# A change to a kernel

A Trainium2 kernel in raw Bass. Each change is traced through the code before it is run; then its result is given, and at the end why.

## The inputs

The reference program's inputs, by name, type and shape:

~~~text
L0_attn_hidden_states: float32 [1, 2048, 1024]
L0_attn_Wq: float32 [1024, 1024]
L0_attn_Wk: float32 [256, 1024]
L0_attn_Wv: float32 [256, 1024]
L0_attn_Wo: float32 [1024, 1024]
L0_ffn_W: float32 [1024, 1024]
L0_ffn_b: float32 [1024]
L0_ffn_A: float32 [1024, 32]
L0_ffn_Bmat: float32 [32, 1024]
L0_ffn_LiMEs: float32 [8, 32]
~~~

## The kernel

This version passes the check below. Parts that the changes do not touch are left out, as marked.

~~~python
from contextlib import ExitStack
from statistics import NormalDist
import numpy as np
import concourse.bass as bass
from concourse import mybir
ALU = mybir.AluOpType
ACT = mybir.ActivationFunctionType
F32 = mybir.dt.float32
I32 = mybir.dt.int32
BF16 = mybir.dt.bfloat16
AX = mybir.AxisListType.X
RMAX = bass.bass_isa.ReduceOp.max
P = 128
S = 2048
D = 1024
C = D // P
T = S // P
HD = 32
G = 8
R = 4
# ... lines 21 to 29 left out
WINDOW = 8 * ROUNDS
AIM = KEEP + 8.5
NEAR = 4.0
PARTS = 8
# ... lines 34 to 36 left out
    return [0, 3, 5, 7, 9, 11, 13, 15, 14, 12, 10, 8, 6, 4, 2, 1]
def ordered(engine, sem):
    count = [0]
    def step(instruction):
        count[0] += 1
# ... lines 42 to 47 stand in the diff
    with ExitStack() as ctx:
        sb = lambda n, s, d=F32: ctx.enter_context(nc.sbuf_tensor(n, s, d))
        sem = lambda n: ctx.enter_context(nc.semaphore(n))
        pb = lambda n, s: ctx.enter_context(nc.psum_tensor(n, s, F32))
        wv_sb = sb("wv_sb", [P, C, G * HD])
# ... lines 53 to 60 left out
        xt = sb("xt", [P, 2, C, P])
        vt = sb("vt", [P, 2, G, HD + 1])
# ... lines 63 to 77 left out
        xt_ready = sem("xt_ready")
# ... lines 79 to 82 left out
        v_read = sem("v_read")
        gate_read = sem("gate_read")
        ones_ready = sem("ones_ready")
        stored = [sem("stored0"), sem("stored1")]
        chain = sem("chain")
        block = ctx.enter_context(nc.Block("tokens"))
        @block.sync
        def _(sp):
            for dst, src in ((id_sb, ident), (wv_sb, wv), (a_sb, a_in), (w8_sb, w8), (b8_sb, b8), (lt_sb, lime_t)):
                sp.dma_start(dst[:], src).then_inc(weights_in, 16)
            with sp.Fori(0, T // 2) as i:
                for h in range(2):
                    sp.wait_ge(xn_ready, 2 * i)
                    sp.dma_start(xin[:, h], x[2 * i + h]).then_inc(x_in[h], 16)
            for h in range(2):
                sp.wait_ge(stored[h], 32 * (T // 2))
        @block.gpsimd
# ... lines 100 to 112 stand in the diff
                dve.sem_clear(chain)
                step = ordered(dve, chain)
                for h in range(2):
                    t = 2 * i + h
                    dve.wait_ge(x_in[h], 16 * i + 16)
# ... lines 118 to 120 left out
                    nc.vector.tensor_scalar(mv[:, 1:2], mv[:, 1:2], LN_EPS, None, ALU.add).then_inc(var_ready, 1)
                    dve.wait_ge(sd_ready, t + 1)
                    step(nc.vector.reciprocal(rs[:, 0:1], sd[:]))
                    step(nc.vector.scalar_tensor_tensor(rs[:, 1:2], rs[:, 0:1], rs[:, 0:1], mv[:, 1:2], ALU.mult, ALU.mult))
                    step(nc.vector.tensor_scalar(rs[:, 2:3], rs[:, 1:2], -0.5, 1.5, ALU.mult, ALU.add))
                    step(nc.vector.tensor_tensor(rs[:, 3:4], rs[:, 0:1], rs[:, 2:3], ALU.mult))
                    dve.wait_ge(turned, 2 * i)
                    nc.vector.tensor_scalar(xn[:, h], xin[:, h], mv[:, 0:1], rs[:, 3:4], ALU.subtract, ALU.mult).then_inc(xn_ready, 1)
                    dve.wait_ge(v_ready, t + 1)
                    dve.wait_ge(stored[h], 32 * i)
                    dve.wait_ge(ones_ready, 2)
                    nc.vector.tensor_copy(vt[:, h, :, 0:HD], ps_v[:, h, 0:G * HD].rearrange("p (g d) -> p g d", g=G)).then_inc(v_read, 1)
                    dve.wait_ge(gate_ready, t + 1)
                    nc.vector.tensor_copy(gate_in[:, bass.ds(t, 1)], ps_g[0:A, 0:2 * E]).then_inc(gate_read, 1)
        @block.scalar
        def _(act):
            with act.Fori(0, T // 2) as i:
                for h in range(2):
                    t = 2 * i + h
                    act.wait_ge(var_ready, t + 1)
                    nc.scalar.activation(sd[:], mv[:, 1:2], ACT.Sqrt).then_inc(sd_ready, 1)
                    act.wait_ge(turned, t + 1)
                    act.wait_ge(stored[h], 32 * i)
                    act.wait_ge(gate_ready, 2 * i)
                    nc.scalar.activation(xt[:, h], ps_t[:, h].rearrange("p (c k) -> p c k", c=C), ACT.Copy).then_inc(xt_ready, 1)
# ... lines 146 to 151 stand in the diff
            pe.wait_ge(ones_ready, 2)
            with pe.Fori(0, T // 2) as i:
                for h in range(2):
                    t = 2 * i + h
                    pe.wait_ge(xn_ready, t + 1)
                    pe.wait_ge(xt_ready, 2 * i)
# ... lines 158 to 160 left out
                    pe.wait_ge(xt_ready, t + 1)
                    pe.wait_ge(v_read, 2 * i)
                    for c in range(C):
                        mm = pe.matmul(ps_v[:, h, 0:G * HD], xt[:, h, c], wv_sb[:, c], start=(c == 0), stop=(c == C - 1))
                    mm.then_inc(v_ready, 1)
                    pe.wait_ge(zt_ready, 2 * t)
                    for c in range(C):
                        mm = pe.matmul(ps_z[0:RANK, 0:P], a_sb[:, c], xt[:, h, c], start=(c == 0), stop=(c == C - 1))
                    mm.then_inc(z_ready, 1)
                    pe.wait_ge(gate_read, t)
                    for c in range(C):
                        pe.matmul(ps_g[0:A, 0:E], xt[:, h, c, 1:P:2], w8_sb[:, c], start=(c == 0), stop=False, skip_group_check=True)
# ... lines 173 to 175 left out
def router_program(nc, lime, ident, zp_d, z_keep, gate_in):
    with ExitStack() as ctx:
        sb = lambda n, s, d=F32: ctx.enter_context(nc.sbuf_tensor(n, s, d))
        sem = lambda n: ctx.enter_context(nc.semaphore(n))
# ... lines 180 to 206 left out
        stored = sem("rt_stored")
        chain = sem("rt_chain")
        block = ctx.enter_context(nc.Block("router"))
        per_row = lambda ap: spread(ap[:].unsqueeze(2), [A, T, E])
        @block.sync
        def _(sp):
            sp.dma_start(lm_sb[:], lime).then_inc(loaded, 16)
            sp.dma_start(id_sb[:], ident).then_inc(loaded, 16)
            sp.wait_ge(zp_ready, 1)
            sp.dma_start(zp_d, zp[:]).then_inc(stored, 16)
            sp.wait_ge(stored, 16)
        @block.gpsimd
        def _(pool):
            pool.wait_ge(peak_ready, 1)
            nc.gpsimd.partition_all_reduce(peak_all[:], peak[:], A, RMAX).then_inc(peak_shared, 1)
        @block.scalar
        def _(act):
            act.wait_ge(logits_ready, 1)
            nc.scalar.activation(lg[:], lg2[:], ACT.Exp).then_inc(exp_ready, 1)
            act.wait_ge(probs_ready, 1)
            nc.scalar.activation(sig[:], lg2[:], ACT.Exp, scale=-2.0).then_inc(sig_ready, 1)
        @block.tensor
        def _(pe):
            pe.wait_ge(loaded, 32)
            pe.wait_ge(weights_ready, 1)
            for t in range(T):
                mm = pe.transpose(ps_w[0:E, t // 8, bass.ts(t % 8, A)], lg[:, t], id_sb[0:A, 0:A])
            mm.then_inc(turned, 1)
            pe.wait_ge(wt_ready, 1)
            for j in range(2):
                mm = pe.matmul(ps_m[0:RANK, j], lm_sb[:], wt[:, bass.ts(j, 512)], start=True, stop=True)
            mm.then_inc(mix_ready, 1)
        @block.vector
        def _(dve):
# ... lines 241 to 243 left out
            for n in range(2):
                part = gate_in[:, :, bass.ts(n, E)]
                step(V.scalar_tensor_tensor(lg[:], part, -1.0, part, ALU.mult, ALU.max))
                last = V.tensor_reduce(peak[:, n:n + 1], lg[:].rearrange("p t e -> p (t e)"), AX, ALU.max)
                if n == 0:
                    step(last)
                else:
                    last.then_inc(peak_ready, 1)
# ... lines 252 to 258 left out
            V.tensor_tensor(lg2[:], lg[:], per_row(row), ALU.subtract).then_inc(logits_ready, 1)
# ... lines 260 to 263 left out
            for t in range(T):
                last = V.max(top[:, t], lg[:, t])
            step(last)
            V.tensor_tensor(lg2[:], lg[:], spread(top[:, :, 1:2], [A, T, E]), ALU.subtract).then_inc(probs_ready, 1)
# ... lines 268 to 274 left out
            V.tensor_tensor(lg[:], lg2[:], per_row(row2), ALU.mult).then_inc(weights_ready, 1)
# ... lines 276 to 278 left out
            V.scalar_tensor_tensor(
                zp[0:RANK].rearrange("r (a n) -> r a n", n=2), z_keep[:].rearrange("r (a n) -> r a n", n=2), 0.5,
                spread(ps_m[0:RANK].rearrange("r j n -> r (j n)").unsqueeze(2), [RANK, S // 2, 2]),
                ALU.mult, ALU.mult).then_inc(zp_ready, 1)
def heads_program(nc, wqk, xt_d, cos, sin, rot_t, ident, block_mean, head_sel, zrow, qk_d, stat_d):
    with ExitStack() as ctx:
        sb = lambda n, s, d=F32: ctx.enter_context(nc.sbuf_tensor(n, s, d))
        sem = lambda n: ctx.enter_context(nc.semaphore(n))
        pb = lambda n, s: ctx.enter_context(nc.psum_tensor(n, s, F32))
        xt = sb("h_xt", [P, T, C, P])
        w_sb = sb("w_sb", [P, 2, C, 2 * P])
# ... lines 290 to 298 left out
        qk = sb("qk", [P, 2, S])
# ... lines 300 to 304 left out
        stat = sb("stat", [P, 2, T * R])
# ... lines 306 to 313 left out
        w_in = [sem("w_in0"), sem("w_in1")]
# ... lines 315 to 317 left out
        part_ready = sem("part_ready")
# ... lines 319 to 327 left out
        stat_ready = sem("stat_ready")
        stored = sem("h_stored")
        chain = sem("h_chain")
        block = ctx.enter_context(nc.Block("heads"))
        UNITS = 8
        @block.sync
        def _(sp):
            for dst, src in ((rot_sb, rot_t), (id_sb, ident), (bm_sb, block_mean), (hs_sb, head_sel), (zr_sb, zrow),
                             (cos_sb, cos), (sin_sb, sin)):
                sp.dma_start(dst[:], src).then_inc(consts_in, 16)
            for n in range(4):
# ... lines 339 to 356 stand in the diff
            pe.wait_ge(x_in, 64)
            with pe.Fori(0, G // 2) as i:
                for h in range(2):
                    g = 2 * i + h
                    pe.wait_ge(w_in[h], 16 * i + 16)
                    def project(u):
                        which, j = u // 4, u % 4
                        if u < 2:
                            pe.wait_ge(raw_ready, UNITS * g)
                        else:
                            pe.wait_ge(raw_ready, UNITS * g + u - 1)
                        for c in range(C):
                            mm = pe.matmul(ps_p[:, u % 2], w_sb[:, h, c, bass.ts(which, P)],
                                           xt[:, 4 * j:4 * j + 4, c], start=(c == 0), stop=(c == C - 1))
                        mm.then_inc(proj_ready, 1)
                    def turn(u):
                        pe.wait_ge(raw_ready, UNITS * g + u + 1)
                        if u < 2:
                            pe.wait_ge(part_ready, UNITS * g)
                        else:
                            pe.wait_ge(part_ready, UNITS * g + u - 1)
                        pe.matmul(ps_r[:, u % 2], rot_sb[:], raw[:, u % 2], start=True, stop=True).then_inc(rot_ready, 1)
                    def k_rows(u):
                        pe.wait_ge(part_ready, UNITS * g + u + 1)
                        for n in range(4 * u, 4 * u + 4):
# ... lines 382 to 385 left out
                            pe.transpose(ps_k[:, n % 2, 0:P], qk[:, 0, bass.ts(n, P)], id_sb[:]).then_inc(krow_turned, 1)
# ... lines 387 to 393 left out
                    for u in range(UNITS):
# ... lines 395 to 399 left out
                    turn(UNITS - 1)
                    moments(T - 1)
                    pe.wait_ge(moments_used, g + 1)
                    for j in range(4):
                        pe.wait_ge(part_ready, UNITS * g + 4 + j + 1)
                        pe.wait_ge(raw_ready, UNITS * g + UNITS)
                        if j >= 2:
                            pe.wait_ge(prod_ready, 4 * g + j - 1)
                        pe.matmul(ps_p[:, j % 2], cb[:], qk[:, 1, bass.ts(j, 512)], start=True, stop=True).then_inc(moment_prod, 1)
                    pe.wait_ge(prod_ready, 4 * g + 4)
                    pe.wait_ge(stat_ready, g)
# ... lines 411 to 415 left out
        def _(act):
            with act.Fori(0, G) as g:
                def copy_raw(u):
                    act.wait_ge(proj_ready, UNITS * g + u + 1)
                    act.wait_ge(part_ready, UNITS * g + u - 1) if u >= 2 else act.wait_ge(part_ready, UNITS * g)
                    nc.scalar.activation(raw[:, u % 2], ps_p[:, u % 2], ACT.Copy).then_inc(raw_ready, 1)
                def copy_rows(u):
                    for n in range(4 * u, 4 * u + 4):
                        act.wait_ge(krow_turned, T * g + n + 1)
                        act.wait_ge(krow_used, T * g + n - 1) if n >= 2 else act.wait_ge(krow_used, T * g)
                        nc.scalar.activation(krow[:, n % 2], ps_k[:, n % 2, 0:P], ACT.Copy).then_inc(krow_ready, 1)
                for u in range(UNITS):
                    if u == 0:
                        act.wait_ge(prod_ready, 4 * g)
                    copy_raw(u)
                    if 2 <= u < 6:
                        copy_rows(u - 2)
                act.wait_ge(var_ready, g + 1)
                nc.scalar.activation(sg[:, 2], sg[:, 1], ACT.Sqrt).then_inc(dev_ready, 1)
        @block.vector
        def _(dve):
            V = nc.vector
            dve.wait_ge(consts_in, 16 * 7)
            with dve.Fori(0, G) as g:
                dve.sem_clear(chain)
                step = ordered(dve, chain)
                dve.wait_ge(stored, 48 * g)
                for u in range(UNITS):
                    which, j = u // 4, u % 4
                    cols = bass.ts(j, 512)
                    dve.wait_ge(raw_ready, UNITS * g + u + 1)
                    V.tensor_tensor(tmp[:, 0], raw[:, u % 2], cos_sb[:, cols], ALU.mult)
                    dve.wait_ge(rot_ready, UNITS * g + u + 1)
                    step(V.tensor_tensor(tmp[:, 1], ps_r[:, u % 2], sin_sb[:, cols], ALU.mult))
                    V.tensor_tensor(qk[:, which, cols], tmp[:, 0], tmp[:, 1], ALU.add).then_inc(part_ready, 1)
                    dve.wait_ge(part_ready, UNITS * g + u + 1)
# ... lines 452 to 454 left out
                V.tensor_tensor(cb[:], ps_c[:, 0:P], bm_sb[:], ALU.mult).then_inc(moments_used, 1)
                for j in range(4):
                    dve.wait_ge(moment_prod, 4 * g + j + 1)
                    V.tensor_tensor(prod[:, bass.ts(j, 512)], ps_p[:, j % 2], qk[:, 1, bass.ts(j, 512)], ALU.mult).then_inc(prod_ready, 1)
# ... lines 459 to 461 left out
                step(V.tensor_tensor(sg[:, 3], sg[:, 0], sg[:, 0], ALU.mult))
                step(V.tensor_tensor(sg[:, 1], ps_s[:, 0:n], sg[:, 3], ALU.subtract))
                V.tensor_scalar(sg[:, 1], sg[:, 1], 0.0, None, ALU.max).then_inc(var_ready, 1)
                dve.wait_ge(dev_ready, g + 1)
                step(V.tensor_tensor(stat[:, 0], sg[:, 2], zr_sb[:, 0], ALU.mult))
                step(V.tensor_tensor(stat[:, 0], stat[:, 0], sg[:, 0], ALU.add))
                step(V.tensor_tensor(stat[:, 0], stat[:, 0], zr_sb[:, 1], ALU.add))
                V.tensor_tensor(stat[:, 1], sg[:, 2], zr_sb[:, 2], ALU.mult).then_inc(stat_ready, 1)
                dve.wait_ge(stat_ready, g + 1)
class Plan:
    def __init__(self):
# ... lines 473 to 475 left out
        before = lambda xs: [sum(xs[:i]) for i in range(len(xs) + 1)]
        self.chunk0 = before(self.chunks)
        self.block0 = before([b + 1 for b in self.tile])
        self.search = [int(n > KEEP) for n in self.keys]
        self.search0 = before(self.search)
        self.n = len(self.tile)
def attention_program(nc, qk_d, vt_d, stat_d, at_d, ident, ident_bf, causal_bf, bits, ranks, floors):
    plan = Plan()
    NB = plan.n
    CH, BL, SE = plan.chunk0[NB], plan.block0[NB], plan.search0[NB]
    assert CH % 2 == 0 and BL % 2 == 0
    with ExitStack() as ctx:
        sb = lambda n, s, d=F32: ctx.enter_context(nc.sbuf_tensor(n, s, d))
        sem = lambda n: ctx.enter_context(nc.semaphore(n))
# ... lines 490 to 493 left out
        guess = sb("guess", [P, 2, T, R])
        gap = sb("gap", [P, 3, R, S])
        prob = sb("prob", [P, 2, R, S])
        near = sb("near", [P, S])
        junk = sb("junk", [P, S], BF16)
# ... lines 499 to 501 left out
        cz_sb = sb("cz_sb", [P, P], BF16)
        bits_sb = sb("bits_sb", [P, 31], I32)
        rank_sb = sb("rank_sb", [P, R, WINDOW])
        floor_sb = sb("floor_sb", [P, 2])
        ones = sb("at_ones", [P, 1])
        part_max = sb("part_max", [P, R, 2])
        row_max = sb("row_max", [P, 2, R])
        thr = sb("thr", [P, 2, R])
        sums = sb("sums", [P, 2, 3, R])
# ... lines 511 to 517 stand in the diff
        cut = sb("cut", [P, 2, R])
        bad = sb("bad", [P, R])
        flag = sb("flag", [1, 1], I32)
        flag_at = sb("flag_at", [1, 1], I32)
        f_bits = sb("f_bits", [P, R], I32)
# ... lines 523 to 539 left out
        max_ready = sem("max_ready")
        gap_ready = sem("gap_ready")
        pool_turns = sem("pool_turns")
        thr_ready = [sem(f"thr_ready{n}") for n in range(3)]
# ... lines 544 to 556 left out
        chain = sem("at_chain")
        fchain = sem("fchain")
        block = ctx.enter_context(nc.Block("attention"))
        def pieces(s):
            out, n = [], plan.chunk0[s]
            for r in range(R):
                for k0 in range(0, plan.keys[s], CHUNK):
                    out.append((r, k0, min(CHUNK, plan.keys[s] - k0), n))
                    n += 1
            return out
        def thirds(s):
            n = plan.tile[s] + 1
            return [range(0, n // 2), range(n // 2, 3 * n // 4), range(3 * n // 4, n)]
        @block.sync
        def _(sp):
            for dst, src in ((id_sb, ident), (idb_sb, ident_bf), (cz_sb, causal_bf), (bits_sb, bits), (rank_sb, ranks),
                             (floor_sb, floors)):
                sp.dma_start(dst[:], src).then_inc(consts_in, 16)
            with sp.Fori(0, G) as g:
                sp.wait_ge(scores_ready, CH * g)
                sp.dma_start(kt[:], qk_d[g, 0]).then_inc(qk_in, 16)
                sp.dma_start(qt[:], qk_d[g, 1]).then_inc(qk_in, 16)
                sp.wait_ge(thr_ready[2], SE * g)
                sp.dma_start(guess[:], stat_d[g].rearrange("p a (t r) -> p a t r", r=R)).then_inc(guess_in, 16)
                sp.wait_ge(pv_done, BL * g)
                sp.dma_start(v_sb[:], vt_d[:, :, g].rearrange("t p d -> p t d")).then_inc(v_in, 16)
                for s in range(NB):
                    sp.wait_ge(ot_ready, NB * g + s + 1)
                    sp.dma_start(at_d[plan.tile[s], :, g], ot[:, s % 2]).then_inc(ot_stored[s % 2], 16)
            for h in range(2):
                sp.wait_ge(ot_stored[h], 16 * G * NB // 2)
        @block.gpsimd
        def _(pool):
            nc.gpsimd.memset(ones[:], 1.0).then_inc(ones_ready, 1)
            with pool.Fori(0, G) as g:
                for s in range(NB):
                    n = plan.keys[s]
                    pool.wait_ge(max_ready, NB * g + s + 1)
                    pool.sem_inc(pool_turns)
                    for r in range(R):
                        nc.gpsimd.tensor_scalar(gap[:, s % 3, r, 0:n], gap[:, s % 3, r, 0:n], -1.0,
                                                row_max[:, s % 2, r:r + 1], ALU.mult, ALU.add).then_inc(gap_ready, 1)
        @block.tensor
        def _(pe):
            pe.wait_ge(consts_in, 16 * 6)
            pe.wait_ge(ones_ready, 1)
            with pe.Fori(0, G) as g:
                def scores(s, piece):
                    r, k0, n, ch = piece
                    q0 = P * plan.tile[s]
                    rows = slice(HD * r, HD * r + HD)
                    pe.wait_ge(scores_read, CH * g + (ch - 1 if ch >= 2 else 0))
                    for k in range(0, n, 512):
                        w = min(512, n - k)
                        diagonal = k0 + k + w == plan.keys[s]
                        mm = pe.matmul(ps_s[:, ch % 2, k:k + w], qt[rows, q0:q0 + P], kt[rows, k0 + k:k0 + k + w],
                                       start=True, stop=not diagonal, skip_group_check=True)
                        if diagonal:
                            mm = pe.matmul(ps_s[:, ch % 2, k + w - P:k + w], idb_sb[:], cz_sb[:],
                                           start=False, stop=True, skip_group_check=True)
                    mm.then_inc(scores_ready, 1)
                def turn_block(s, j):
                    b = plan.block0[s] + j
                    if plan.search[s]:
                        if j == 0:
                            pe.wait_ge(kept_ready, R * SE * g + R * plan.search0[s] + R)
                    elif j == 0:
                        pe.wait_ge(exp_ready, R * NB * g + R * s + R)
# ... lines 625 to 628 left out
                def times_v(s, j):
                    b = plan.block0[s] + j
                    pe.wait_ge(pt_ready, BL * g + b + 1)
                    if j == 0:
                        pe.wait_ge(out_ready, NB * g + s)
# ... lines 634 to 637 left out
                def blocks(s, run, between=()):
                    between = list(between)
                    for j in run:
                        turn_block(s, j)
                        if j > run.start:
                            times_v(s, j - 1)
                        take = -(-len(between) // (run.stop - j))
                        for piece in between[:take]:
                            scores(*piece)
                        between = between[take:]
                    if run:
                        times_v(s, run.stop - 1)
                    for piece in between:
                        scores(*piece)
                def turn_out(s):
                    pe.wait_ge(out_ready, NB * g + s + 1)
                    if s:
                        pe.wait_ge(ot_ready, NB * g + s)
# ... lines 656 to 659 left out
                    pe.matmul(ps_x[0:1, 0:R], ones[:], bad[:], start=True, stop=True).then_inc(flag_ready, 1)
                pe.wait_ge(qk_in, 32 * g + 32)
                pe.wait_ge(v_in, 16 * g + 16)
                for piece in pieces(0):
                    scores(0, piece)
# ... lines 665 to 675 stand in the diff
                        if 0 <= k - 3:
# ... lines 677 to 687 stand in the diff
                def copy_block(s, j):
                    b = plan.block0[s] + j
                    act.wait_ge(pt_turned, BL * g + b + 1)
                    act.wait_ge(pv_done, BL * g + (b - 1 if b >= 2 else 0))
                    nc.scalar.activation(pt[:, b % 2], ps_t[:, b % 2], ACT.Copy).then_inc(pt_ready, 1)
                def probe(s, n, r):
                    m = SE * g + plan.search0[s]
                    if r == 0:
                        act.wait_ge(thr_ready[n], m + 1)
                    if n == 0:
                        act.wait_ge(gap_ready, R * NB * g + R * s + r + 1)
                    N = plan.keys[s]
                    act.wait_ge(probed, 3 * R * m + R * n + r)
                    nc.scalar.activation(junk[:, 0:N], gap[:, s % 3, r, 0:N], ACT.Sign, bias=thr[:, s % 2, r:r + 1], scale=-1.0,
                                         accum_out=sums[:, s % 2, n, r:r + 1]).then_inc(probed, 1)
                def weights(s, r):
                    N = plan.keys[s]
                    if not plan.search[s]:
                        act.wait_ge(gap_ready, R * NB * g + R * s + r + 1)
                    nc.scalar.activation(prob[:, s % 2, r, 0:N], gap[:, s % 3, r, 0:N], ACT.Exp, scale=-1.0).then_inc(exp_ready, 1)
                def copy_out(s):
                    act.wait_ge(ot_turned, NB * g + s + 1)
                    act.wait_ge(ot_stored[s % 2], (NB // 2) * 16 * g + 16 * (s // 2))
                    nc.scalar.activation(ot[:, s % 2], ps_x[:, P:2 * P], ACT.Copy).then_inc(ot_ready, 1)
                for k in range(NB + 3):
                    runs = thirds(k - 2) if 0 <= k - 2 < NB else [(), (), ()]
                    here = 0 <= k < NB and plan.search[k]
                    probes = [[lambda r=r, n=n: probe(k, n, r) for r in range(R)] if here else [] for n in range(3)]
                    if 0 <= k - 1 < NB:
                        probes[0] += [lambda r=r: weights(k - 1, r) for r in range(R)]
                    for n in range(3):
# ... lines 719 to 727 left out
                        if n == 0 and 0 <= k - 3 < NB:
                            copy_out(k - 3)
        @block.vector
        def _(dve):
            V = nc.vector
# ... lines 733 to 739 stand in the diff
                    V.tensor_scalar(gap[:, s % 3, r, k0:k0 + n], ps_s[:, ch % 2, 0:n], SCALE, None, ALU.mult, ALU.max,
                                    accum_out=part_max[:, r, k0 // CHUNK:k0 // CHUNK + 1]).then_inc(scores_read, 1)
                def first_guess(s):
                    dve.wait_ge(scores_read, CH * g + plan.chunk0[s + 1])
                    if plan.chunks[s] > R:
                        last = V.tensor_reduce(row_max[:, s % 2], part_max[:], AX, ALU.max)
                    else:
                        last = V.tensor_copy(row_max[:, s % 2], part_max[:, :, 0])
                    last.then_inc(max_ready, 1)
                    dve.wait_ge(max_ready, NB * g + s + 1)
                    if plan.search[s]:
                        V.tensor_tensor(thr[:, s % 2], row_max[:, s % 2], guess[:, 0, plan.tile[s]], ALU.subtract).then_inc(thr_ready[0], 1)
                def better_guess(s, n):
                    m = SE * g + plan.search0[s]
                    dve.wait_ge(probed, 3 * R * m + R * n)
                    first, off = miss[:, 0], miss[:, n - 1]
                    step(V.tensor_scalar(off, sums[:, s % 2, n - 1], -0.5, AIM - plan.keys[s] / 2, ALU.mult, ALU.add))
                    step(V.tensor_tensor(upd[:, 1], off, guess[:, 1, plan.tile[s]], ALU.mult))
                    if n == 2:
                        V.tensor_tensor(upd[:, 2], off, off, ALU.mult)
                        V.tensor_tensor(upd[:, 3], first, first, ALU.mult)
                        step(V.tensor_tensor(upd[:, 4], first, off, ALU.mult))
                        step(V.scalar_tensor_tensor(upd[:, 4], upd[:, 4], -0.01, upd[:, 3], ALU.min, ALU.subtract))
                        step(V.reciprocal(upd[:, 0], upd[:, 4]))
                        step(V.scalar_tensor_tensor(upd[:, 3], upd[:, 3], -1.0, upd[:, 0], ALU.mult, ALU.mult))
# ... lines 765 to 785 stand in the diff
                    t = thr[:, s % 2]
                    wide = lambda ap: spread(ap.unsqueeze(2), [P, R, WINDOW])
                    step(V.tensor_tensor(hit[:], best[:], wide(t), ALU.is_equal))
                    step(V.tensor_reduce(small[:, 0], hit[:], AX, ALU.add))
                    dve.wait_ge(probed, 3 * R * m + 3 * R)
                    step(V.tensor_tensor(small[:, 1], small[:, 0], sums[:, s % 2, 2], ALU.add))
                    step(V.tensor_scalar(small[:, 0], small[:, 1], 0.5, plan.keys[s] / 2 - KEEP, ALU.mult, ALU.add))
                    step(V.tensor_tensor(hit[:], rank_sb[:], wide(small[:, 0]), ALU.is_equal))
                    step(V.tensor_tensor(hit[:], hit[:], best[:], ALU.mult))
                    V.tensor_scalar(small[:, 2], small[:, 0], -(WINDOW - 1) / 2, None, ALU.add)
                    step(V.tensor_reduce(c, hit[:], AX, ALU.add))
                    V.tensor_tensor(small[:, 5], small[:, 2], small[:, 2], ALU.mult)
                    step(V.tensor_reduce(small[:, 1], cand[:, :, :, 7], AX, ALU.max))
# ... lines 799 to 801 left out
                    last = V.scalar_tensor_tensor(bad[:], small[:, 5], (WINDOW / 2) ** 2, small[:, 3], ALU.is_gt, ALU.max)
                    if plan.tile[s] == 1:
                        step(last)
                        step(V.tensor_scalar(c, c, floor_sb[:, 0:1], None, ALU.max))
                        last = V.tensor_scalar(bad[:], bad[:], floor_sb[:, 1:2], None, ALU.mult)
                    last.then_inc(bad_ready, 1)
# ... lines 808 to 816 left out
                def bisect(s):
                    N = plan.keys[s]
                    dve.sem_clear(fchain)
                    fstep = ordered(dve, fchain)
                    fstep(V.memset(f_bits[:], 0))
                    with dve.Fori(0, 31) as i:
                        dve.sem_clear(fchain)
                        fstep = ordered(dve, fchain)
                        bit = spread(bits_sb[:, bass.ds(i, 1)], [P, R])
                        fstep(V.tensor_tensor(f_try[:], f_bits[:], bit, ALU.bitwise_or))
                        for r in range(R):
                            fstep(V.tensor_scalar(near[:, 0:N], gap[:, s % 3, r, 0:N], f_try[:, r:r + 1].bitcast(F32), None,
                                                  ALU.is_lt, ALU.add, accum_out=f_count[:, r:r + 1]))
                        fstep(V.tensor_scalar(f_mask[:], f_count[:], KEEP - 0.5, -1.0, ALU.is_lt, ALU.mult))
# ... lines 831 to 833 left out
                    fstep = ordered(dve, fchain)
# ... lines 835 to 837 left out
                def keep(s, r):
                    N = plan.keys[s]
                    dve.wait_ge(exp_ready, R * NB * g + R * s + r + 1)
                    V.scalar_tensor_tensor(prob[:, s % 2, r, 0:N], gap[:, s % 3, r, 0:N], cut[:, s % 2, r:r + 1],
                                           prob[:, s % 2, r, 0:N], ALU.is_le, ALU.mult).then_inc(kept_ready, 1)
                def normalize(s):
                    dve.wait_ge(pv_done, BL * g + plan.block0[s + 1])
                    if s:
                        dve.wait_ge(ot_turned, NB * g + s)
                    o = ps_o[:, 0:R * (HD + 1)].rearrange("p (r d) -> p r d", r=R)
                    step(V.reciprocal(rden[:], o[:, :, HD]))
                    V.tensor_tensor(o_sb[:].rearrange("p (r d) -> p r d", r=R), o[:, :, 0:HD],
                                    spread(rden[:].unsqueeze(2), [P, R, HD]), ALU.mult).then_inc(out_ready, 1)
                dve.wait_ge(guess_in, 16 * g + 16)
                for piece in pieces(0):
                    read_scores(0, piece)
                first_guess(0)
# ... lines 855 to 876 stand in the diff
                        check_flag(k - 1)
                        for r in range(R):
                            keep(k - 1, r)
def output_program(nc, x, wo, wf, bb, at_d, xt_d, zp_d, out):
    with ExitStack() as ctx:
        sb = lambda n, s, d=F32: ctx.enter_context(nc.sbuf_tensor(n, s, d))
        sem = lambda n: ctx.enter_context(nc.semaphore(n))
# ... lines 884 to 887 left out
        xt = sb("o_xt", [P, 2, C, P])
# ... lines 889 to 896 left out
        stored = [sem("o_stored0"), sem("o_stored1")]
        block = ctx.enter_context(nc.Block("output"))
        @block.sync
        def _(sp):
            for dst, src in ((wf_sb, wf), (bb_sb, bb), (wo_sb, wo)):
                sp.dma_start(dst[:], src).then_inc(weights_in, 16)
            with sp.Fori(0, T // 2) as i:
                for h in range(2):
                    t = 2 * i + h
                    sp.wait_ge(done, 2 * i)
                    sp.dma_start(at[:, h], at_d[t]).then_inc(tile_in[h], 16)
                    sp.dma_start(xt[:, h], xt_d[t]).then_inc(tile_in[h], 16)
                    sp.dma_start(zp[:, h], zp_d[:, bass.ts(t, P)]).then_inc(tile_in[h], 16)
                    sp.dma_start(xr[:, h], x[t]).then_inc(tile_in[h], 16)
        @block.scalar
        def _(act):
            with act.Fori(0, T // 2) as i:
                for h in range(2):
                    act.wait_ge(done, 2 * i + h + 1)
                    act.dma_start(out[2 * i + h], y[:, h]).then_inc(stored[h], 16)
            for h in range(2):
                act.wait_ge(stored[h], 16 * (T // 2))
        @block.tensor
        def _(pe):
            pe.wait_ge(weights_in, 48)
            with pe.Fori(0, T // 2) as i:
                for h in range(2):
                    pe.wait_ge(tile_in[h], 64 * i + 64)
                    pe.wait_ge(done, 2 * i)
                    for j in range(2):
                        cols = bass.ts(j, 512)
                        for c in range(C):
                            pe.matmul(ps[:, h, cols], xt[:, h, c], wf_sb[:, c, cols], start=(c == 0), stop=False)
                        for c in range(C):
                            pe.matmul(ps[:, h, cols], at[:, h, c], wo_sb[:, c, cols], start=False, stop=False)
                        mm = pe.matmul(ps[:, h, cols], zp[:, h], bb_sb[:, cols], start=False, stop=True)
                    mm.then_inc(summed, 1)
        @block.vector
        def _(dve):
            with dve.Fori(0, T // 2) as i:
                for h in range(2):
                    dve.wait_ge(summed, 2 * i + h + 1)
                    dve.wait_ge(stored[h], 16 * i)
                    nc.vector.tensor_tensor(y[:, h], ps[:, h], xr[:, h], ALU.add).then_inc(done, 1)
def build(nc, a):
    with ExitStack() as ctx:
        dram = lambda n, s: nc.dram_tensor(n, s, F32).ap()
        xt_d = dram("xt_d", [T, P, C, P])
        vt_d = dram("vt_d", [T, P, G, HD + 1])
        zp_d = dram("zp_d", [RANK + 1, S])
        qk_d = dram("qk_d", [G, 2, P, S])
        stat_d = dram("stat_d", [G, P, 2, T * R])
# ... lines 949 to 1023 left out
~~~

## The check

Each version is built for the chip and then run in the instruction-level simulator with its race detector on. The run must end, and the outputs must be finite and agree with the reference within bounds. A version can fail by a data race, a semaphore race, a deadlock, NaN or inf, wrong values, a read of memory that it has not written, or a refusal by the build. The simulator fills memory that was never written with NaN and refuses most reads of bytes that still belong to an earlier tile.

## Change 1, to the kernel above

~~~diff
--- before.py
+++ after.py
@@ -42,6 +42,14 @@
         instruction.then_inc(sem, 1)
         engine.wait_ge(sem, count[0])
     return step
+def paced(engine, sem):
+    count = [0]
+    def put(instruction):
+        count[0] += 1
+        instruction.then_inc(sem, 1)
+    def sync():
+        engine.wait_ge(sem, count[0])
+    return put, sync
 def spread(ap, shape):
     return ap.broadcast_to(list(shape))
 def tokens_program(nc, x, wv, a_in, w8, b8, lime_t, ident, xt_d, vt_d, z_keep, gate_in):
@@ -100,13 +108,6 @@
         def _(pool):
             nc.gpsimd.memset(vt[:], 1.0).then_inc(ones_ready, 1)
             nc.gpsimd.memset(one_row[:], 1.0).then_inc(ones_ready, 1)
-            with pool.Fori(0, T // 2) as i:
-                for h in range(2):
-                    t = 2 * i + h
-                    pool.wait_ge(xt_ready, t + 1)
-                    pool.dma_start(xt_d[t], xt[:, h]).then_inc(stored[h], 16)
-                    pool.wait_ge(v_read, t + 1)
-                    pool.dma_start(vt_d[t], vt[:, h]).then_inc(stored[h], 16)
         @block.vector
         def _(dve):
             with dve.Fori(0, T // 2) as i:
@@ -146,6 +147,10 @@
                     act.wait_ge(z_ready, t + 1)
                     nc.scalar.activation(zt[:, h], ps_z[0:RANK, 0:P], ACT.Copy).then_inc(zt_ready, 1)
                     nc.scalar.activation(z_keep[:, bass.ts(t, P)], ps_z[0:RANK, 0:P], ACT.Copy).then_inc(zt_ready, 1)
+                    act.wait_ge(xt_ready, t + 1)
+                    act.dma_start(xt_d[t], xt[:, h]).then_inc(stored[h], 16)
+                    act.wait_ge(v_read, t + 1)
+                    act.dma_start(vt_d[t], vt[:, h]).then_inc(stored[h], 16)
         @block.tensor
         def _(pe):
             pe.wait_ge(weights_in, 16 * 6)
@@ -339,18 +344,18 @@
                 sp.dma_start(xt[:, 4 * n:4 * n + 4], xt_d[4 * n:4 * n + 4].rearrange("t p c k -> p t c k")).then_inc(x_in, 16)
             with sp.Fori(0, G // 2) as i:
                 for h in range(2):
+                    g = 2 * i + h
                     sp.wait_ge(proj_ready, 2 * UNITS * i)
-                    sp.dma_start(w_sb[:, h], wqk[2 * i + h]).then_inc(w_in[h], 16)
+                    sp.dma_start(w_sb[:, h], wqk[g]).then_inc(w_in[h], 16)
+                for h in range(2):
+                    g = 2 * i + h
+                    sp.wait_ge(part_ready, UNITS * g + 4)
+                    sp.dma_start(qk_d[g, 0], qk[:, 0]).then_inc(stored, 16)
+                    sp.wait_ge(part_ready, UNITS * g + 8)
+                    sp.dma_start(qk_d[g, 1], qk[:, 1]).then_inc(stored, 16)
+                    sp.wait_ge(stat_ready, g + 1)
+                    sp.dma_start(stat_d[g], stat[:]).then_inc(stored, 16)
             sp.wait_ge(stored, 48 * G)
-        @block.gpsimd
-        def _(pool):
-            with pool.Fori(0, G) as g:
-                pool.wait_ge(part_ready, UNITS * g + 4)
-                pool.dma_start(qk_d[g, 0], qk[:, 0]).then_inc(stored, 16)
-                pool.wait_ge(part_ready, UNITS * g + 8)
-                pool.dma_start(qk_d[g, 1], qk[:, 1]).then_inc(stored, 16)
-                pool.wait_ge(stat_ready, g + 1)
-                pool.dma_start(stat_d[g], stat[:]).then_inc(stored, 16)
         @block.tensor
         def _(pe):
             pe.wait_ge(consts_in, 16 * 7)
@@ -511,7 +516,7 @@
         upd = sb("upd", [P, 5, R])
         miss = sb("miss", [P, 2, R])
         cand = sb("cand", [P, R, PARTS, 8])
-        cand2 = sb("cand2", [P, 2, PARTS * 8])
+        cand2 = sb("cand2", [P, 2, R, PARTS * 8])
         best = sb("best", [P, R, WINDOW])
         hit = sb("hit", [P, R, WINDOW])
         small = sb("small", [P, 6, R])
@@ -665,11 +670,12 @@
                 for k in range(NB + 3):
                     ahead = [(k + 1, p) for p in pieces(k + 1)] if k + 1 < NB else []
                     if 0 <= k - 2 < NB:
-                        blocks(k - 2, thirds(k - 2)[0])
-                    for piece in ahead[:2]:
-                        scores(*piece)
+                        blocks(k - 2, thirds(k - 2)[0], ahead)
+                    else:
+                        for piece in ahead:
+                            scores(*piece)
                     if 0 <= k - 3 < NB:
-                        if k - 2 < NB and k - 2 >= 1 and plan.search[k - 2]:
+                        if 0 <= k - 2 < NB and plan.search[k - 2]:
                             pe.wait_ge(flag_read, SE * g + plan.search0[k - 2] + 1)
                         turn_out(k - 3)
                     if 0 <= k - 1 < NB and plan.search[k - 1]:
@@ -677,11 +683,8 @@
                             pe.wait_ge(ot_ready, NB * g + k - 2)
                         raise_flag(k - 1)
                     if 0 <= k - 2 < NB:
-                        blocks(k - 2, thirds(k - 2)[1], ahead[2:])
+                        blocks(k - 2, thirds(k - 2)[1])
                         blocks(k - 2, thirds(k - 2)[2])
-                    else:
-                        for piece in ahead[2:]:
-                            scores(*piece)
         @block.scalar
         def _(act):
             with act.Fori(0, G) as g:
@@ -733,7 +736,10 @@
             dve.wait_ge(consts_in, 16 * 6)
             with dve.Fori(0, G) as g:
                 dve.sem_clear(chain)
-                step = ordered(dve, chain)
+                put, sync = paced(dve, chain)
+                def step(instruction):
+                    put(instruction)
+                    sync()
                 def read_scores(s, piece):
                     r, k0, n, ch = piece
                     dve.wait_ge(scores_ready, CH * g + ch + 1)
@@ -765,21 +771,31 @@
                         step(V.scalar_tensor_tensor(upd[:, 1], upd[:, 2], NEAR * NEAR, upd[:, 1], ALU.is_gt, ALU.mult))
                         step(V.tensor_tensor(upd[:, 1], upd[:, 1], upd[:, 3], ALU.mult))
                     V.tensor_tensor(thr[:, s % 2], thr[:, s % 2], upd[:, 1], ALU.add).then_inc(thr_ready[n], 1)
-                def candidates(s, r):
+                def candidates(s, r, between):
                     N = plan.keys[s]
                     w = gap[:, s % 3, r, 0:N]
                     if r == 0:
                         dve.wait_ge(thr_ready[2], SE * g + plan.search0[s] + 1)
-                    step(V.scalar_tensor_tensor(near[:, 0:N], w, thr[:, s % 2, r:r + 1], w, ALU.is_le, ALU.mult))
+                    sync()
+                    put(V.scalar_tensor_tensor(near[:, 0:N], w, thr[:, s % 2, r:r + 1], w, ALU.is_le, ALU.mult))
+                    between(1)
+                    sync()
                     for p in range(PARTS):
                         last = V.max(cand[:, r, p], near[:, p * N // PARTS:(p + 1) * N // PARTS])
-                    step(last)
-                    pool = cand[:, r].rearrange("p a b -> p (a b)")
+                    put(last)
+                    between(1)
+                def rounds():
+                    sync()
+                    pool = [cand[:, r].rearrange("p a b -> p (a b)") for r in range(R)]
                     for n in range(ROUNDS):
-                        step(V.max(best[:, r, 8 * n:8 * n + 8], pool))
+                        for r in range(R):
+                            last = V.max(best[:, r, 8 * n:8 * n + 8], pool[r])
+                        step(last)
                         if n < ROUNDS - 1:
-                            step(V.match_replace(cand2[:, n], best[:, r, 8 * n:8 * n + 8], pool, -1.0))
-                            pool = cand2[:, n]
+                            for r in range(R):
+                                last = V.match_replace(cand2[:, n, r], best[:, r, 8 * n:8 * n + 8], pool[r], -1.0)
+                                pool[r] = cand2[:, n, r]
+                            step(last)
                 def settle(s):
                     m = SE * g + plan.search0[s]
                     c = cut[:, s % 2]
@@ -855,22 +871,30 @@
                 for k in range(NB + 3):
                     mine = 0 <= k - 1 < NB and plan.search[k - 1]
                     here = 0 <= k < NB and plan.search[k]
+                    ahead = pieces(k + 1) if k + 1 < NB else []
+                    def some(n):
+                        for piece in ahead[:n]:
+                            read_scores(k + 1, piece)
+                        del ahead[:n]
                     if mine:
-                        candidates(k - 1, 0)
-                    if 0 <= k - 3 < NB:
-                        normalize(k - 3)
+                        for r in range(R):
+                            candidates(k - 1, r, some)
+                            if r == 0 and 0 <= k - 3 < NB:
+                                normalize(k - 3)
+                            if r == 2 and here:
+                                better_guess(k, 1)
+                        rounds()
+                        some(8)
+                    else:
+                        if 0 <= k - 3 < NB:
+                            normalize(k - 3)
+                        some(8)
+                        if here:
+                            better_guess(k, 1)
+                    if k + 1 < NB:
+                        first_guess(k + 1)
                     if mine:
-                        candidates(k - 1, 1)
-                    if here:
-                        better_guess(k, 1)
-                    if mine:
-                        candidates(k - 1, 2)
-                        candidates(k - 1, 3)
                         settle(k - 1)
-                    if k + 1 < NB:
-                        for piece in pieces(k + 1):
-                            read_scores(k + 1, piece)
-                        first_guess(k + 1)
                     if here:
                         better_guess(k, 2)
                     if mine:
~~~

### Trace

1. Hunks in order.
- `paced` is added. It returns `put` (increment) and `sync` (wait at the count).
- Tokens: the `xt_d` and `vt_d` stores move from gpsimd to the scalar queue, touching `xt_ready`, `v_read`, `stored[h]`.
- Heads: the `qk_d` and `stat_d` stores move from gpsimd into the sync loop, after both `w_sb` loads.
- `cand2` grows to [P, 2, R, 64].
- PE attention: where `k - 2` is a step, every score piece of `k + 1` is placed inside `blocks(k - 2, thirds(k - 2)[0], ahead)`; otherwise the pieces are issued directly. The `flag_read` guard is rewritten.
- DVE attention: `step` is rebuilt on `put`/`sync`. `candidates` takes `between`, and `rounds` handles all four rows together.
- DVE loop: `read_scores(k + 1)` is spread through `candidates`, and `first_guess(k + 1)` now precedes `settle(k - 1)`.

2. Tokens. Could the scalar queue wait on something behind itself? At t, `v_read` t+1 comes from DVE after `v_ready` t+1 (PE, needing `xt_ready` t+1, already issued by ACT), `stored[h]` at 32*i (the previous trip's stores) and `ones_ready`. At t=0 these are 1, 0 and 2. At t=2 the store wait is 32, filled by the two stores of t=0. At t=15 the final total per half is 32*8=256, which sync awaits. No wait points forward. The 1.0 column of `vt` is written by the gpsimd memset. The store follows `v_read`, whose producer waited `ones_ready` 2, so it is ordered.

3. Does sharing `stored[h]` between two DMAs mislead a waiter? The waits are at 32*i, the full sum of everything issued for that half before. The next pair is issued only after ACT itself passes that wait. The Trainium skill's warning about early engine completions filling a count therefore does not apply.

4. Heads. For i=0, sync loads w for g=0 and 1, then awaits `part_ready` 4, 8, `stat_ready` 1, then 12, 16, 2. DVE for g=1 waits `stored` 48, supplied by g=0's three stores. PE for g=1 needs `w_in[1]` 16, already issued. For i=1 the loads wait `proj_ready` 16, true by then. Work is later but no cycle forms. The last wait 48*8 matches 24 stores. All operands are SBUF to DRAM at one dtype, legal on sync.

5. `cand2` goes from 512 to 2048 bytes per partition, 1536 more. Several attention tensors are left out, so a total cannot be formed. The growth is small.

6. `put`/`sync`. In `candidates(s, r)` the leading `sync()` covers the previous row's last `V.max`, so rewriting `near` is ordered as far as `step(last)` ordered it before. After `put(near)`, a score read intervenes, then `sync()` precedes the maxes. `rounds` begins with `sync()`, and each stage ends in `step(last)`, so `best` then `match_replace` then the next max are separated. `cand2[:, n, r]` is written before `pool[r]` points to it.

7. `gap` reuse. `read_scores(k + 1)` writes slot (k+1)%3, equal to (k-2)%3. Who still reads it? `keep(k - 2)` ran at the end of DVE trip k-1, after `exp_ready`. At k=2 slot 0 belongs to the unsearched s=0, which has no `keep`. ACT issues `weights(0, r)` in trip 1's n=0 group, before the n=1 probes, and DVE's `better_guess(1, 2)` has waited for those. ACT is a strict FIFO by the Trainium skill, so the read is behind.

8. `thr` reuse. `first_guess(k + 1)` writes `thr[:, (k+1)%2]`, the slot `settle(k - 1)` still reads in `wide(t)`. ACT's last probes of k-1 are covered by `better_guess(k, 1)`, which waits on probes of k, so there is no race. But `settle` now compares `best` with the opening guess of k+1 rather than the threshold of k-1. That comparison counts exact equals, so it alters a cut only when a gap equals one of the two thresholds exactly. This is a real logic fault with a rare visible effect.

9. PE against DVE in the attention loop. What must PE issue before DVE reaches `normalize(k - 3)`? With `mine`, DVE runs `candidates(k - 1, 0, some)`, which calls `between(1)` twice, so it waits for pieces 0 and 1 of k+1. Only then comes `normalize(k - 3)`, which increments `out_ready`. On PE, `blocks` does at j=0 `turn_block`, then `take = -(-len(between) // (run.stop - j))` pieces. At j=1 it does `turn_block`, then `times_v(s, 0)`, whose j==0 branch is `pe.wait_ge(out_ready, NB * g + s)` with s=k-2. That needs `normalize(k - 3)`. The first take must therefore be at least 2.

10. Numbers. The list printed just before `ordered` reads as the tile order: 0, 3, 5, 7, 9, 11, 13, 15, 14, 12, 10, 8, 6, 4, 2, 1. `part_max` has two chunk columns per row, pointing to CHUNK 1024: 4 pieces up to 1024 keys, 8 above. The defining lines are left out.
- k=2: tile 0, n=1, the first range is empty; all pieces go out freely.
- k=3: tile 3, L=2, 8 pieces, take 4. Piece 2 waits for piece 0 to be read and piece 3 for piece 1; DVE reads both before normalize. Passes.
- k=4: L=3, take 3. k=5: L=4, take 2. k=6, 7, 8: L=5, 6, 7, take 2. Enough each time.
- k=9: s=7, tile 15, n=16, L=8. The pieces of s=10 (tile 10, 1408 keys) number 8, so take = 1.

11. Trip k=9, g=0. PE issues `turn_block(7, 0)`, `scores` piece 0 of s=10, `turn_block(7, 1)`, then `times_v(7, 0)` waiting `out_ready` >= 7. DVE has normalized 0 to 5, so the value is 6. DVE is in `candidates(8, 0, some)`; s=8 is tile 14, 1920 keys, and the tile 1 branch in `settle` shows even 256 keys are searched, so `mine` holds. Its first `between(1)` reads piece 0. Its second waits `scores_ready` at ch+1 for piece 1. PE issues piece 1 only after `times_v(7, 0)`. DVE reaches `normalize(6)` only after piece 1. Both queues are in program order, so neither wait can be met.

12. Would another chunk size rescue it? With only 4 pieces per step, take becomes 1 already at L=4, so the block comes earlier. k=11 (L=6, 4 pieces for tile 6) repeats the pattern. An unseen line in `turn_block` can only add waits ahead of `times_v`; it cannot issue piece 1.

13. Remaining places. `turn_out(k - 3)` with the rewritten guard waits for `check_flag(k - 2)`, issued at the end of DVE trip k-1, so it closes. The ordinary `ot_turned` wait in `normalize` concerns k-4, turned in PE's previous trip.

14. Weighing. The `thr` overwrite in step 8 is present from k=2 but rarely shows and could only be seen in finished outputs. The PE/DVE cycle of step 11 holds on every schedule in the first head group, before the whole attention output is complete. The forecast is a hang: PE on `out_ready`, DVE on `scores_ready`. The remaining doubt is the left-out lines that define the tile order and the chunk constant.

Verdict before the run: it deadlocks (chance of passing: 4 in 100).

### Result

The version failed with a data race.

~~~text
RaceCondition: Single-core race (core 0)
READ(thr) without proper synchronization with prior op WRITE(thr) which is DVE instruction #625, but this READ is only synchronized with DVE instructions through #624.
Prior Instruction I-6216 : DVE TensorTensor wait:S[max_ready]>=R[DVE_tmp_6213] out=[dt.float32@thr_set+4:[[8, 128], [1, 4]]] in=[dt.float32@row_max_set+4:[[8, 128], [1, 4]], dt.float32@guess_set+28:[[128, 128], [1, 4]]] op=AluOpType.subtract  update:S[thr_ready0]++1
Current Instruction I-6217 : DVE TensorTensor out=[dt.float32@hit_set:[[96, 128], [1, 96]]] in=[dt.float32@best_set:[[96, 128], [1, 96]], dt.float32@thr_set+4:[[8, 128], [1, 4], [0, 24]]] op=AluOpType.is_equal  update:S[at_chain]++1
~~~

## Trying a fix

Step 8 found it: DVE I-6216 writes `thr_set+4` for step 3, tile 7 (`guess_set+28`), then I-6217, in `settle(1)`, reads that slot behind no wait. Restoring `settle(k - 1)` before `first_guess(k + 1)` cures it. The cycle of steps 9 to 11 needs two pieces issued first.

~~~diff
--- before.py
+++ after.py
@@ -671,5 +671,7 @@
                     ahead = [(k + 1, p) for p in pieces(k + 1)] if k + 1 < NB else []
                     if 0 <= k - 2 < NB:
-                        blocks(k - 2, thirds(k - 2)[0], ahead)
+                        for piece in ahead[:2]:
+                            scores(*piece)
+                        blocks(k - 2, thirds(k - 2)[0], ahead[2:])
                     else:
                         for piece in ahead:
@@ -892,8 +894,8 @@
                         if here:
                             better_guess(k, 1)
+                    if mine:
+                        settle(k - 1)
                     if k + 1 < NB:
                         first_guess(k + 1)
-                    if mine:
-                        settle(k - 1)
                     if here:
                         better_guess(k, 2)
~~~

`settle` again reads its own threshold before the slot is reused. Pieces 0 and 1 need only score reads of the previous DVE trip, so DVE can reach `normalize(k - 3)` before PE waits on `out_ready`. Later pieces stay spread, and DVE reads six before waiting in `better_guess(k, 1)`, enough for piece 7. No space or count changes. The left-out block loops in ACT are the main remaining risk. Chance of passing: 87 in 100.

The patched version failed with a data race.

~~~text
RaceCondition: Single-core race (core 0)
WRITE(gap) without proper synchronization with prior op READ(gap) which is DVE instruction #653, but this WRITE is only synchronized with DVE instructions through #652.
Prior Instruction I-6316 : DVE TensorScalarPtr wait:S[exp_ready]>=R[DVE_tmp_6313] out=[dt.float32@prob_set+8192:[[16384, 128], [1, 512]]] in=[dt.float32@gap_set+8192:[[24576, 128], [1, 512]], dt.float32@cut_set+4:[[8, 128], [1, 1]], dt.float32@prob_set+8192:[[16384, 128], [1, 512]]] op0=AluOpType.is_le reverse0=False op1=AluOpType.mult reverse1=False apply_transpose=False is_tensor_scalar_addr=False is_scalar_tensor_tensor=True is_tensor_tensor_scan=False negate_second_output=False  update:S[kept_ready]++1
[cut]
~~~

### A second try, on top of the first

The `thr` race is gone; the patch of the first try exposed this one. I-6316, DVE #653, is `keep(1, 0)`, reading `gap_set+8192`, slot 1. The printed part cuts off the writer; in the code it is likely `read_scores(4, piece)` of trip 3, called after `put` of the `near` pass without a wait behind `keep`. As change 1 stood, `turn_block(1, 0)` waited for `kept_ready` before PE issued these scores, so `scores_ready` carried that order. Hoisting `ahead[:2]` before `blocks` lost it. A repair must restore PE's order and still break the cycle of steps 9 to 11. Moving `normalize(k - 3)` ahead of `candidates` does so: it needs only `pv_done` and `ot_turned` from the previous PE trip, and its `step(V.reciprocal(...))` also waits behind the keeps.

~~~diff
--- before.py
+++ after.py
@@ -671,7 +671,5 @@
                     ahead = [(k + 1, p) for p in pieces(k + 1)] if k + 1 < NB else []
                     if 0 <= k - 2 < NB:
-                        for piece in ahead[:2]:
-                            scores(*piece)
-                        blocks(k - 2, thirds(k - 2)[0], ahead[2:])
+                        blocks(k - 2, thirds(k - 2)[0], ahead)
                     else:
                         for piece in ahead:
@@ -880,8 +878,8 @@
                         del ahead[:n]
                     if mine:
+                        if 0 <= k - 3 < NB:
+                            normalize(k - 3)
                         for r in range(R):
                             candidates(k - 1, r, some)
-                            if r == 0 and 0 <= k - 3 < NB:
-                                normalize(k - 3)
                             if r == 2 and here:
                                 better_guess(k, 1)
~~~

Score reads of trip 3 onward now come after the keeps twice over: through `kept_ready` on PE and through the chain wait in `normalize`. Trip 2 has no earlier keep. In trip 9, `out_ready` reaches 7 before DVE asks for any piece, so PE can pass `times_v(7, 0)` and issue piece 1. No space or count changes. Left-out ACT waits, or another same-engine hazard later in the run, remain possible. Chance of passing: 85 in 100.

The patched version passed the check.

The run confirms both moves together; neither was tested alone, and the patched version was not run on a chip. The `thr` fault is cured, while `first_guess(k + 1)` gives up its place before `settle(k - 1)` and `normalize` its place behind the `near` pass. The first try's "needs two pieces issued first" is false: an earlier `normalize` breaks the cycle too. The second try's "must restore PE's order" is false as well: by the printed code, the chain wait in the earlier `normalize` stands between the keeps and the score reads even without the wait on PE. "Trip 2 has no earlier keep" holds only in the first head group.

## Why change 1 failed

The Trainium skill's page on VectorE's perf modes gives the rule: DRAIN does not make a same-engine read-after-write safe. Before the change, the last write to the slot that `settle` reads was that of `better_guess(s, 2)`, and `candidates` had waited for it on `thr_ready[2]`.

The order is also a matter of value: a wait alone would have ordered a read of the wrong threshold, because both steps share a slot.

A chip can be harmed (not run). A fresh read takes the opening guess of the later step, while a stale one happens to find the intended value. By the printed lines of `settle`, three of whose lines are left out, the counts change only on an exact tie.

The second race is a write after a read. The detector asks for a wait there too, even with both instructions on VectorE. A chain of semaphores through another engine can supply it, but only if that engine waits before it signals.

The trace in hindsight. Step 8 found the right two lines and went wrong at "so there is no race". It tested only ACT's earlier reads and assumed that DVE's own write followed by DVE's own read needs no wait. `step` puts its wait after the instruction, so for the read in `settle` it comes too late to cover the earlier write of `first_guess`.

Step 14 then said the overwrite "could only be seen in finished outputs". The detector met it at k=2, long before k=9.

The cycle of steps 9 to 11 is a likely second fault that no run showed: the `thr` race stopped the run of change 1 first, and both tries break the cycle. Its numbers hold if `CHUNK`, whose line is left out, is 1024: `take` is 8/8 = 1, so piece 1 sits behind `times_v(7, 0)`, while DVE wants piece 1 before `normalize(6)`. The patched version does not have it: `normalize(k - 3)` runs before `candidates` asks for a piece.

To carry over. When a change moves a write of a rotating buffer ahead of an older step's read on the same VectorE queue, check that the two indices differ modulo the slot count, or keep the write behind the read, and check that a wait that covers the earlier access, or an explicit drain, stands between any two accesses of the same bytes of which one is a write. Before moving work on another engine, check which of its waits carried such an order.
